# Draining of finished PSUM accumulators in the paced collection steps of the GNN edge kernel

A Trainium2 kernel in Tile, reviewed for correctness before it was run.

## The reference

~~~python
import numpy as np
import jax
import jax.numpy as jnp
def _softmax(x, axis=-1):
    return jax.nn.softmax(x, axis=axis)
def _gelu(x):
    return jax.nn.gelu(x, approximate=True)
def _silu(x):
    return jax.nn.silu(x)
def _sigmoid(x):
    return jax.nn.sigmoid(x)
def _layernorm(x, axis=-1, eps=1e-05):
    m = jnp.mean(x, axis=axis, keepdims=True)
    v = jnp.var(x, axis=axis, keepdims=True)
    return (x - m) / jnp.sqrt(v + eps)
def _scatter_add(tgt, idx, src, axis=0):
    return tgt.at[idx].add(src)
def _segment_sum(src, seg, n):
    return jax.ops.segment_sum(src, seg, n)
kernel_name = 'mk_gnn_preln_d1_gnn_r8_e6f850'
def setup_inputs(seed: int=0):
    np.random.seed(seed)
    _w = jnp.asarray
    def _rec_inputs():
        import jax
        import jax.numpy as jnp
        _gk = jax.random.key(seed)
        x = -0.000202 + 1 * jax.random.normal(jax.random.fold_in(_gk, 1), (12500, 128), jnp.float32)
        _s = jax.random.randint(jax.random.fold_in(_gk, 2), (200000,), 0, 12500, jnp.int32)
        _d = jax.random.randint(jax.random.fold_in(_gk, 3), (200000,), 0, 12500, jnp.int32)
        _loop = jnp.arange(12500, dtype=jnp.int32)
        src = jnp.concatenate([_s, _d, _loop])
        dst = jnp.concatenate([_d, _s, _loop])
        _o = jnp.argsort(dst, stable=True)
        src = src[_o]
        dst = dst[_o]
        edge_attr_20 = -8.62073e-06 + 0.999901 * jax.random.normal(jax.random.fold_in(_gk, 12), (412500, 20), jnp.float32)
        edge_weight = jax.random.uniform(jax.random.fold_in(_gk, 13), (412500,), jnp.float32, 0.0, 0.999999)
        return (x, src, dst, edge_attr_20, edge_weight)
    x, src, dst, edge_attr_20, edge_weight = _rec_inputs()
    def _L0_gnn_setup():
        import jax, jax.numpy as jnp
        import numpy as np
        N_ATOMS = 6250
        N_EDGES = 200000
        N_ATOM_BASIS = 128
        N_RBF = 20
        N_FILTERS = 128
        LOG2 = 0.6931471805599453
        def ssp(x):
            return jax.nn.softplus(x) - LOG2
        key = jax.random.key(seed)
        ks = jax.random.split(key, 16)
        x = jax.random.normal(ks[0], (N_ATOMS, N_ATOM_BASIS), dtype=jnp.float32)
        f_ij = jax.random.normal(ks[1], (N_EDGES, N_RBF), dtype=jnp.float32)
        rcut_ij = jax.random.uniform(ks[2], (N_EDGES,), dtype=jnp.float32)
        idx_i = jnp.sort(jax.random.randint(ks[3], (N_EDGES,), 0, N_ATOMS))
        idx_j = jax.random.randint(ks[4], (N_EDGES,), 0, N_ATOMS)
        s = lambda fi: 1.0 / np.sqrt(fi)
        W_in2f = jax.random.normal(ks[5], (N_ATOM_BASIS, N_FILTERS), dtype=jnp.float32) * s(N_ATOM_BASIS)
        W_f1 = jax.random.normal(ks[6], (N_RBF, N_FILTERS), dtype=jnp.float32) * s(N_RBF)
        b_f1 = jnp.zeros((N_FILTERS,), dtype=jnp.float32)
        W_f2 = jax.random.normal(ks[7], (N_FILTERS, N_FILTERS), dtype=jnp.float32) * s(N_FILTERS)
        b_f2 = jnp.zeros((N_FILTERS,), dtype=jnp.float32)
        W_o1 = jax.random.normal(ks[8], (N_FILTERS, N_ATOM_BASIS), dtype=jnp.float32) * s(N_FILTERS)
        b_o1 = jnp.zeros((N_ATOM_BASIS,), dtype=jnp.float32)
        W_o2 = jax.random.normal(ks[9], (N_ATOM_BASIS, N_ATOM_BASIS), dtype=jnp.float32) * s(N_ATOM_BASIS)
        b_o2 = jnp.zeros((N_ATOM_BASIS,), dtype=jnp.float32)
        return {'x': x, 'f_ij': f_ij, 'rcut_ij': rcut_ij, 'idx_i': idx_i, 'idx_j': idx_j, 'W_in2f': W_in2f, 'W_f1': W_f1, 'b_f1': b_f1, 'W_f2': W_f2, 'b_f2': b_f2, 'W_o1': W_o1, 'b_o1': b_o1, 'W_o2': W_o2, 'b_o2': b_o2}
    _L0_gnn_all = _L0_gnn_setup()
    _L0_gnn_in = {k: v for k, v in _L0_gnn_all.items() if k in ('W_in2f', 'W_f1', 'b_f1', 'W_f2', 'b_f2', 'W_o1', 'b_o1', 'W_o2', 'b_o2')}
    del _L0_gnn_all
    return {'x': x, 'src': src, 'dst': dst, 'edge_attr_20': edge_attr_20, 'edge_weight': edge_weight, 'L0_gnn_W_in2f': _L0_gnn_in['W_in2f'], 'L0_gnn_W_f1': _L0_gnn_in['W_f1'], 'L0_gnn_b_f1': _L0_gnn_in['b_f1'], 'L0_gnn_W_f2': _L0_gnn_in['W_f2'], 'L0_gnn_b_f2': _L0_gnn_in['b_f2'], 'L0_gnn_W_o1': _L0_gnn_in['W_o1'], 'L0_gnn_b_o1': _L0_gnn_in['b_o1'], 'L0_gnn_W_o2': _L0_gnn_in['W_o2'], 'L0_gnn_b_o2': _L0_gnn_in['b_o2']}
def reference(x, src, dst, edge_attr_20, edge_weight, L0_gnn_W_in2f, L0_gnn_W_f1, L0_gnn_b_f1, L0_gnn_W_f2, L0_gnn_b_f2, L0_gnn_W_o1, L0_gnn_b_o1, L0_gnn_W_o2, L0_gnn_b_o2):
    import jax
    import jax.numpy as jnp
    def _L0_gnn_ref(x, f_ij, rcut_ij, idx_i, idx_j, W_in2f, W_f1, b_f1, W_f2, b_f2, W_o1, b_o1, W_o2, b_o2):
        import jax, jax.numpy as jnp
        import numpy as np
        N_ATOMS = 6250
        N_EDGES = 200000
        N_ATOM_BASIS = 128
        N_RBF = 20
        N_FILTERS = 128
        LOG2 = 0.6931471805599453
        def ssp(x):
            return jax.nn.softplus(x) - LOG2
        h = x @ W_in2f
        Wij = ssp(f_ij @ W_f1 + b_f1) @ W_f2 + b_f2
        Wij = Wij * rcut_ij[:, None]
        x_ij = h[idx_j] * Wij
        agg = jax.ops.segment_sum(x_ij, idx_i, num_segments=h.shape[0])
        out = ssp(agg @ W_o1 + b_o1) @ W_o2 + b_o2
        return out
    h = jnp.maximum(_layernorm(x, axis=-1), 0.0)
    x = x + _L0_gnn_ref(h, edge_attr_20, edge_weight, src, dst, L0_gnn_W_in2f, L0_gnn_W_f1, L0_gnn_b_f1, L0_gnn_W_f2, L0_gnn_b_f2, L0_gnn_W_o1, L0_gnn_b_o1, L0_gnn_W_o2, L0_gnn_b_o2)
    return x
~~~

## The kernel before

This version deadlocked:

~~~text
DeadlockException: Deadlock detected!
Tile acc_32367 (needed by I-32368, InstMatmult from kernel.py::813) is waiting for a slot of tag 'acc' (without tag= or offset=, a tile's tag is its name) of pool 'psum' (bufs=1); all of that tag's slots are held by acc_32024.
Tile to_32384 (needed by I-32385, InstTensorTensor from kernel.py::793) is waiting for a slot of tag 'to' (without tag= or offset=, a tile's tag is its name) of pool 'edge' (bufs=5); all of that tag's slots are held by to_32252, to_32308, to_32310, to_32312, to_32382.
Tile m_32378 (needed by I-32379, InstDMACopy from kernel.py::781) is waiting for a slot of tag 'm' (without tag= or offset=, a tile's tag is its name) of pool 'edge' (bufs=7); all of that tag's slots are held by m_32125, m_32189, m_32191, m_32250, m_32302, m_32304, m_32306.
If the tiles on a line above must be live at the same time, raise bufs= for their tag or give some of them another tag.
  line 1214, in kernel: with tile.TileContext(nc) as tc:
~~~

Parts that the change does not touch are left out, as marked.

~~~python
from contextlib import ExitStack
import concourse.bass as bass
import concourse.tile as tile
from concourse import mybir
from concourse.ap import dram_disjoint_views
from concourse.masks import make_identity
from concourse._compat import with_exitstack
F32 = mybir.dt.float32
BF16 = mybir.dt.bfloat16
F16 = mybir.dt.float16
I32 = mybir.dt.int32
AF = mybir.ActivationFunctionType
ALU = mybir.AluOpType
PSUM = bass.MemoryType.PSUM
P = 128
TG = 16
CH = 512
NCHUNK = TG * P // CH
QT = CH // P
SEGS = (88, 44, 30, 14, 14, 8, 4)
XK = 300
RW = P + 1
VIEWS = 16
BG = 8
ZR = 8
ZN = 1
WR = 42
PK = 2
HOLD = 16
BACK = 16
UT = 6
BIG = float(1 << 11)
EPS = 1e-5
FIRST = 64
NEAR = 2 * P
# ... lines 36 to 58 left out
):
    nc = tc.nc
    N, D = x.shape
    NG = f_t.shape[0]
    RBF = w_f1.shape[0]
    NT = NG * TG
    assert D == P and src_t.shape == (P, NT)
    NTILE = ceil_div(N, P)
    SUMT = ceil_div(N + P, P)
    parts = next(n for n in range(3, SUMT + 1) if SUMT % n == 0)
    const = ctx.enter_context(tc.tile_pool(name="const", bufs=1))
    NBLK = NTILE
    NFLAG = 6 * len(SEGS) + 9
    QB = QT * NBLK
    assert sum(SEGS) == NG
    NCH = ceil_div(n_edges, CH)
    class Segment:
        def __init__(self, k):
            self.g0 = sum(SEGS[:k])
            self.c0 = self.g0 * NCHUNK
            self.c1 = min((self.g0 + SEGS[k]) * NCHUNK, NCH)
            own = [c * CH * N // n_edges for c in (self.c0, self.c1)]
            self.b0 = max(0, own[0] - P // 2) // (P * BG) * BG
# ... lines 82 to 97 left out
    def sbuf(name, shape, dtype=F32):
        return const.tile(shape, dtype, name=name)
    def spread(t, n):
        return t[:, None, :].to_broadcast([t.shape[0], n, P])
    QN = QT * P
    NQ = ceil_div(N, QN)
    NC = NG * NCHUNK
    NPART = ceil_div(NC, P)
    WP = 3 * WR
# ... lines 107 to 139 left out
    ln = ctx.enter_context(tc.tile_pool(name="ln", bufs=2))
    state = ctx.enter_context(tc.tile_pool(name="state", bufs=1))
    early_room = state.tile([P, NTILE * P], F32, name="early_room", tag="agg")
# ... lines 143 to 149 left out
    NP = NC // PK
# ... lines 151 to 156 left out
    def load_x(q):
        n = min(QT, NTILE - q * QT)
        full = min(n, N // P - q * QT)
        xb = ln.tile([P, QT, P], F32, name="xb")
# ... lines 161 to 195 left out
    def relative(k):
        n = parts_c[k][1]
        d0 = ln.tile([P, 1], F32, name="d0")
# ... lines 199 to 203 left out
    def ranges(psum):
        ends = ln.tile([P, 2, NPART], F32, name="ends", bufs=1)
# ... lines 206 to 214 left out
        worst = ln.tile([P, 1], F32, name="worst_rel", bufs=1)
        nc.vector.tensor_reduce(worst, ends, axis=mybir.AxisListType.XY, op=ALU.max)
        nbad = psum.tile([P, QT, P], F32, name="nbad", tag="acc")[:1, 0, :1]
# ... lines 218 to 258 left out
    def biases(psum):
        nc.vector.tensor_scalar(nbf1, bf1, -1.0, None, op0=ALU.mult)
        b12 = psum.tile([P, QT, P], F32, name="b12", tag="acc")[:, 0, :]
# ... lines 262 to 268 left out
    def late_biases(psum):
        nc.vector.tensor_scalar(nbo1, bo1, -1.0, None, op0=ALU.mult)
        b12 = psum.tile([P, QT, P], F32, name="b12_out", tag="acc")[:, 0, :]
# ... lines 272 to 275 left out
    def make_h(q, psum):
# ... lines 277 to 282 left out
        st = ln.tile([P, QT, 6], F32, name="st")
        mv = ln.tile([P, QT, 2], F32, name="mv")
# ... lines 285 to 287 left out
        rs = ln.tile([P, QT], F32, name="rs")
# ... lines 289 to 291 left out
        ve = ln.tile([P, QT], F32, name="ve")
        nc.vector.tensor_scalar(ve[:, :n], mv[:, :n, 1], EPS, -0.5, op0=ALU.add, op1=ALU.mult)
        r2 = ln.tile([P, QT], F32, name="r2")
# ... lines 295 to 302 left out
        xps = psum.tile([P, QT, P], F32, name="xps", tag="acc")
        for i in range(n):
            nc.tensor.transpose(xps[:, i, :], xb[:, i, :], ident)
        xT = ln.tile([P, QT, P], F32, name="xT")
        nc.scalar.activation(xT[:, :n, :], xps[:, :n, :], AF.Relu)
        yield
        hps = psum.tile([P, QT, P], F32, name="hps", tag="acc")
        for i in range(n):
            nc.tensor.matmul(hps[:, i, :], xT[:, i, :], win, start=True, stop=True)
        hb = ln.tile([P, QT, 3, P], BF16, name="hb")
# ... lines 313 to 362 left out
    def finish(t0, n, sT, quad, psum, z, xo=None, bank=("v", 3)):
        pieces = x_pieces(t0, n)
        if xo is None:
            xo = quad.tile([P, QT, P], F32, name="xo", bufs=6)
# ... lines 367 to 370 left out
        a_n = quad.tile([P, 2, CH], F32, name="a_out", tag="a", bufs=2)[:, 0, :n * P]
        r_n = quad.tile([P, 2, CH], F32, name="r_out", tag="r", bufs=3)[:, 0, :n * P]
# ... lines 373 to 377 left out
        v = psum.tile([P, QT, P], F32, name="v_out", tag=bank[0], bufs=bank[1])
# ... lines 379 to 387 left out
    def anyway(edge, quad, psum):
        none = edge.tile([P, SUMT // parts * P], F32, name="none", bufs=1)
# ... lines 390 to 393 left out
        with tc.For_i(0, NG, 1) as g:
            f = edge.tile([P, CH], F32, name="f")
# ... lines 396 to 399 left out
            for name, t in (("src", src_t), ("dst", dst_t)):
                e = edge.tile([P, TG], I32, name=name)
                nc.sync.dma_start(e, t[:, bass.ds(g * TG, TG)])
                ends.append(e)
            rcut = edge.tile([P, TG], F32, name="rcut")
            nc.sync.dma_start(rcut, rcut_t[:, bass.ds(g * TG, TG)])
            src = edge.tile([P, TG], F32, name="src_f")
            nc.vector.tensor_copy(src, ends[0])
            a = edge.tile([P, NCHUNK, CH], F32, name="a")
            r = edge.tile([P, NCHUNK, CH], F32, name="r")
            for c in range(NCHUNK):
                z = psum.tile([P, 2, CH], F32, name="z")[:, 0, :]
# ... lines 412 to 415 left out
            count = edge.tile([P, TG], F32, name="count")
            other = edge.tile([P, TG], F32, name="other")
            row = edge.tile([P, TG], I32, name="row")
            for t in range(TG):
                c, i = divmod(t, QT)
                nodes = psum.tile([P, P], F32, name="nodes")
                nc.tensor.transpose(nodes, src[:, t:t + 1].to_broadcast([P, P]), ident)
                same = quad.tile([P, P], F32, name="same")
                nc.vector.tensor_scalar(same, nodes, src[:, t:t + 1], rcut[:, t:t + 1],
                                        op0=ALU.is_equal, op1=ALU.mult)
                mark = quad.tile([P, P], F32, name="mark")
# ... lines 427 to 435 left out
                near = quad.tile([P, 3, P], BF16, name="near")
# ... lines 437 to 439 left out
                v = psum.tile([P, P], F32, name="v", bufs=3)
                nc.tensor.matmul(v, r[:, c, i * P:(i + 1) * P], wf2, start=True, stop=True)
                hg = quad.tile([P, P], F32, name="hg")
                nc.vector.tensor_add(hg, near[:, 1, :], near[:, 2, :])
                nc.vector.tensor_add(hg, hg, near[:, 0, :])
                m = quad.tile([P, P], F32, name="m")
                nc.vector.tensor_add(m, v, bf2)
                nc.vector.tensor_mul(m, m, hg)
                acc = psum.tile([P, P], F32, name="acc")
                nc.tensor.matmul(acc, same, m, start=True, stop=True)
                o = quad.tile([P, P], F32, name="o")
# ... lines 451 to 454 left out
        for t0 in range(0, NTILE, QT):
            n = min(QT, NTILE - t0)
            o = quad.tile([P, QT, P], F32, name="s_out")
            nc.sync.dma_start(o[:, :n, :], sums[t0 * P:(t0 + n) * P, :].rearrange("(c p) f -> p c f", p=P))
            tps = psum.tile([P, QT, P], F32, name="t_out", tag="nodes")
            for i in range(n):
                nc.tensor.transpose(tps[:, i, :], o[:, i, :], ident)
            sT = quad.tile([P, QT, P], F32, name="sT")
            nc.scalar.activation(sT[:, :n, :], tps[:, :n, :], AF.Copy)
            z = psum.tile([P, 2, CH], F32, name="z_out", tag="z")[:, 0, :]
            for _ in finish(t0, n, sT[:, :n, :].rearrange("p c f -> p (c f)"), quad, psum, z):
                pass
    with tc.tile_pool(name="edge", bufs=2) as edge, tc.tile_pool(
        name="quad", bufs=3
    ) as quad, tc.tile_pool(name="psum", bufs=1, space=PSUM) as psum, tc.tile_pool(name="state_ps", bufs=1, space=PSUM) as state_ps:
        NB = 2
        SB = 8
        kept = {}
        free = state_ps.tile([P, CH], F32, name="free")[:, :QB]
        free_v = free.rearrange("p (t b) -> p t b", b=NBLK)
        numbers = state_ps.tile([P, CH], F32, name="numbers")
# ... lines 476 to 503 left out
        def behind(inst, k, i):
            if k - BACK >= 0:
                tc.add_manual_dep(inst.ins, puts[(k - BACK) * QT + i],
# ... lines 507 to 509 left out
        class Group:
            def __init__(self, g):
                self.g = g
                self.seg = next(s for s in segs if s.g0 * NCHUNK <= g * NCHUNK < s.c1)
                self.n = min(NCHUNK, NCH - g * NCHUNK)
                if g % NB == 0:
                    f = edge.tile([P, NB, CH], F32, name="f")
# ... lines 517 to 520 left out
                if i % SB == 0:
                    w = min(SB, ceil_div(self.seg.c1, NCHUNK) - g) * TG
                    cols = slice(g * TG, g * TG + w)
                    src_i = edge.tile([P, SB * TG], I32, name="src_i")
                    nc.sync.dma_start(src_i[:, :w], src_t[:, cols])
                    rcut = edge.tile([P, SB * TG], F32, name="rcut")
# ... lines 527 to 532 left out
                self.rel = edge.tile([WP, NCHUNK, CH], BF16, name="rel", bufs=4)
# ... lines 534 to 539 left out
            def rows(self, c):
# ... lines 541 to 557 left out
                self.near[c] = edge.tile([WP, P], BF16, name="near", bufs=8)
# ... lines 559 to 563 left out
            def edges(self):
                if len(self.cols) == 3:
                    w, src_i, _ = self.cols
                    part = edge.tile([P, SB * TG], I32, name="part")
                    nc.vector.tensor_scalar(part[:, :w], src_i[:, :w], 7, None,
                                            op0=ALU.logical_shift_right)
                    blk = edge.tile([P, SB * TG], F32, name="blk")
# ... lines 571 to 573 left out
                    place = edge.tile([P, SB * TG], F32, name="place")
# ... lines 575 to 577 left out
            def starts(self):
                if len(self.cols) == 5:
                    w, blk = self.cols[0], self.cols[3]
                    seg = self.seg
                    row = edge.tile([P, 2, SB * TG], F32, name="row_of")
# ... lines 583 to 591 left out
                    start = edge.tile([P, SB * TG], F32, name="start")
# ... lines 593 to 603 left out
            def hidden(self, c):
                z = psum.tile([P, 2, CH], F32, name="z")
# ... lines 606 to 612 left out
            def hidden_log(self, c):
                z = self.pair[c]
                a = quad.tile([P, 2, CH], F32, name="a", bufs=2)
# ... lines 616 to 619 left out
            def half_log(self, k):
                if k == 0:
                    self.half = self.pair[0], quad.tile([P, 2, CH], F32, name="a", bufs=2)
# ... lines 623 to 625 left out
            def half_end(self, k):
                if k == 0:
                    self.pair[0] = quad.tile([P, 2, CH], F32, name="r")
# ... lines 629 to 631 left out
            def hidden_end(self, c):
                z, a = self.pair[c]
                r = quad.tile([P, 2, CH], F32, name="r")
                nc.vector.scalar_tensor_tensor(r, z, nbf1, a, op0=ALU.max, op1=ALU.add)
                self.pair[c] = r
            def blocks(self, c):
                inb = quad.tile([P, QT, NBLK], F16, name="inb")
# ... lines 639 to 643 left out
            def rank(self, c):
                seg = self.seg
                if c == 0:
                    self.top = edge.tile([P, TG], F32, name="top")
                    self.slot = edge.tile([P, TG], I32, name="slot", bufs=8)
# ... lines 649 to 687 left out
            def used(self):
                used = state.tile([1, QT, NBLK], F32, name="used")
                nc.vector.tensor_copy(used.rearrange("p t b -> p (t b)"), free[0:1, :])
                return used
            def limit(self, k, op, bound, used):
                ext = state.tile([1, 1], F32, name="ext")
# ... lines 694 to 696 left out
            def window(self, c):
                at = quad.tile([WP, CH], BF16, name="at")
# ... lines 699 to 701 left out
            def bias(self, c):
                v = psum.tile([P, QT, P], F32, name="v", bufs=3)
# ... lines 704 to 723 left out
            def picked(self, c, ps):
                hg = quad.tile([P, QT, P], F32, name="hg")
# ... lines 726 to 730 left out
            def message(self, c, v, hg):
                o = quad.tile([P, QT, RW], F32, name="o", bufs=BACK)
# ... lines 733 to 735 left out
            def scatter(self, c, after=None):
                views = self.seg.views
                o = self.o.pop(c)
                for i in range(QT):
# ... lines 740 to 747 left out
                    if i == 0 and after is not None:
                        tc.add_manual_dep(
# ... lines 750 to 753 left out
                    if i == 0 and self.g * NCHUNK + c == self.seg.cleared:
                        for name in self.seg.clears:
                            tc.add_manual_dep(
                                put.ins, name,
                                mybir.DependencyInfo(mybir.DependencyClass.Sync,
                                                     mybir.DependencyReason.DATA),
                                reason="cleared slots")
        class Collect:
            def __init__(self, seg):
                self.seg = seg
                self.units = []
                b = 0
                while b < NBLK:
                    T = seg.tiles(b)
                    n = next(n for n in (4, 2, 1) if n == 1 or n * T <= UT and b % n == 0
                             and b + n <= NBLK and seg.tiles(b + n - 1) == T)
                    k = ceil_div(T, UT)
                    cuts = [T * i // k for i in range(k + 1)]
                    self.units += [(b, n, t0, t1 - t0) for t0, t1 in zip(cuts, cuts[1:])]
                    b += n
                self.m, self.to, self.acc, self.done = {}, {}, {}, []
            def load(self, u):
                if u >= len(self.units):
                    return
                b, nb, t0, nt = self.units[u]
                T, r = self.seg.tiles(b), self.seg.row(b)
                m = edge.tile([P, UT, RW], F32, name="m", bufs=7)
                nc.sync.dma_start(
                    m[:, :nb * nt, :].rearrange("p (b t) f -> p b (t f)", b=nb),
                    self.seg.table[r:r + nb * T * P, :]
                    .rearrange("(b p t) f -> p b t f", p=P, t=T)[:, :, t0:t0 + nt, :]
                    .rearrange("p b t f -> p b (t f)"))
                self.m[u] = m
            def compare(self, u, engine=nc.vector):
                _, nb, _, nt = self.units[u]
                n = nb * nt
                to = edge.tile([P, UT, P], F32, name="to", bufs=5)
                m = self.m[u]
                if engine is nc.vector:
                    nc.vector.tensor_tensor(to[:, :n, :],
                                            count_ps[:, None, :].to_broadcast([P, n, P]),
                                            m[:, :n, P:].to_broadcast([P, n, P]),
                                            op=ALU.is_equal)
                else:
                    for j in range(n):
                        engine.tensor_scalar(to[:, j, :], places, m[:, j, P:], None,
                                             op0=ALU.is_equal)
                self.to[u] = to
            def add(self, u):
                b0, nb, t0, nt = self.units[u]
                m, to = self.m.pop(u), self.to.pop(u)
                for j in range(nb * nt):
                    b, t = b0 + j // nt, t0 + j % nt
                    i = b % QT
                    if i == 0 and t == 0:
                        banks = BANKS if "rest" in kept else BANKS[:1]
                        tag, bufs = banks[b // QT % len(banks)]
                        self.acc[b // QT] = psum.tile([P, QT, P], F32, name="acc", tag=tag,
                                                      bufs=bufs)
                    nc.tensor.matmul(self.acc[b // QT][:, i, :], m[:, j, :P], to[:, j, :],
                                     start=t == 0, stop=t == self.seg.tiles(b) - 1)
                    if t == self.seg.tiles(b) - 1 and (i == QT - 1 or b == NBLK - 1):
                        self.done.append(b)
                        owed.append(self)
            def ends(self, u):
                b0, nb, t0, nt = self.units[u]
                b = b0 + nb - 1
                return t0 + nt == self.seg.tiles(b) and (b % QT == QT - 1 or b == NBLK - 1)
            def keep(self):
                for b in self.done:
                    b0 = b // QT * QT
                    acc = self.acc.pop(b // QT)
                    if "agg" not in kept:
                        kept["agg"] = state.tile([P, NBLK, P], F32, name="agg")
                    sums_b = kept["agg"][:, b0:b + 1, :]
                    if self.seg is segs[0]:
                        nc.scalar.activation(sums_b, acc[:, :b + 1 - b0, :], AF.Copy)
                    else:
                        nc.vector.tensor_add(sums_b, sums_b, acc[:, :b + 1 - b0, :])
                self.done = []
        BANKS = [("acc", 1), ("v", 3)]
        groups = {}
        NEXT = table_of.index(1) - 1
        LG, LW, LR, LZ = 12, 6, 6, 4
        DELAY, BEYOND = BACK + 1, 20
        HEAD = (0, 2, 4)
        def of(k):
            return groups[k // NCHUNK], k % NCHUNK
        hgs, ats, vs, bs = {}, {}, {}, {}
        summed = []
        owed = []
        made = {}
        def part(name, upto, make):
            for j in range(made.get(name, -1) + 1, min(upto, NCH - 1) + 1):
                make(*of(j))
                made[name] = j
        def pairs(make):
            return lambda g, c: None if c % 2 else make(g, c)
        def rows(g, c):
            g.rows(c)
        def blocks(g, c):
            if c == 0:
                g.columns()
            g.blocks(c)
        def hidden(g, c):
            g.hidden(c)
        def hidden_log(g, c):
            g.hidden_log(c)
        def hidden_end(g, c):
            g.hidden_end(c)
        def window(g, c):
            g.window(c)
            ats[g.g * NCHUNK + c] = g.at_w
        def group(j):
            if j not in groups and j < NG:
                groups[j] = Group(j)
        def ranks(j):
            if 0 <= j < NCH:
                g, c = of(j)
                g.rank(c)
                yield
                g.rank_end(c)
        tops, ps = [], {}
        waiting = []
        LAG, PACED = 1, 24
        def step(k, units=()):
            def has(j):
                return 0 <= j < NCH
            for j in range(max(groups) + 1, min(k + LG, 2 * k + 8) // NCHUNK + 1):
                group(j)
            part("rows", min(k + LW, 2 * k + 5, NEXT if k < NEXT - 3 else NCH), rows)
            for c, u in units:
                c.load(u + AHEAD)
            def message(k):
                g, c = of(k)
                g.message(c, vs.pop(k), hgs.pop(k))
                waiting.append(k)
                scatter(k)
            def scatter(k, after=None):
                while waiting and (waiting[0] < PACED or k >= NCH - PACED // 2
                                   or after is not None and waiting[0] <= k - LAG):
                    j = waiting.pop(0)
                    g, c = of(j)
                    g.scatter(c, after if j >= PACED and k < NCH - PACED // 2 else None)
            if k < NCH:
                for c, u in units:
                    c.compare(u)
            if k in vs:
                message(k)
            if not k:
                next(h[1])
            for r in tops:
                for _ in r:
                    pass
            tops.clear()
            def keep():
                for c in owed:
                    c.keep()
                owed.clear()
            if k < NCH or not units:
                keep()
            if has(k + 1):
                g, c = of(k + 1)
                hgs[k + 1] = g.picked(c, ps.pop(k + 1))
                if k + 1 not in vs:
                    vs[k + 1] = g.value(c, bs.pop(k + 1))
                    scatter(k, kept["v"])
            if k in HEAD:
                part("log", k + LZ - 1, pairs(hidden_log))
            if has(k + 2):
                g, c = of(k + 2)
                if k + 2 not in ps:
                    ps[k + 2] = psum.tile([P, QT, P], F32, name="picked", tag="v", bufs=3)
                g.pick(c, ats.pop(k + 2), ps[k + 2])
                if k + 2 > 0:
                    bs[k + 2] = g.bias(c)
            part("window", k + 3, window)
            if k not in HEAD:
                part("end", min(k + LZ - 2, made.get("log", -1)), pairs(hidden_end))
            part("blocks", min(k + LR + 1, 2 * k + 3), blocks)
            for c, u in units if k >= NCH else ():
                c.compare(u)
                keep()
            if 0 <= k < HEAD[-1]:
                message(k + 1)
            upto = max(made["rank"], min(k + LR, 2 * k + 3))
            ready = [ranks(j) for j in range(made["rank"] + 1, upto + 1)]
            made["rank"] = upto
            for r in ready[:-1]:
                for _ in r:
                    pass
            for r in ready[-1:]:
                next(r, None)
                tops.append(r)
            if k in HEAD:
                part("end", made["log"] - 1, pairs(hidden_end))
            elif k != -1:
                part("log", min(k + LZ - 1, made["hidden"]), pairs(hidden_log))
            if k not in HEAD[:-1]:
                part("hidden", k + LZ, pairs(hidden))
            for c, u in units:
                summed.append((c, u))
                while len(summed) > (2 if k < NCH - 1 else 1):
                    c, u = summed.pop(0)
                    c.add(u)
        zeros = {}
        units = {}
        collects = [Collect(seg) for seg in segs]
        AHEAD = 3
        clears = [(seg, d) for seg in segs for d in clear(seg)]
        due = [seg.cleared - 20 if seg is segs[0] else seg.c0 - 10 for seg in segs]
        todo = [sum(seg is s for s, _ in clears) for seg in segs]
        t0, i = 8, 0
        while i < len(segs):
            j = max(range(i, len(segs)), key=lambda j: sum(todo[i:j + 1]) / (due[j] - t0))
            n = sum(todo[i:j + 1])
            for m in range(n):
                zeros.setdefault(t0 + m * (due[j] - t0) // n, []).append(clears.pop(0))
            t0, i = due[j], j + 1
        at = [min(seg.c1 + DELAY, NCH) for seg in segs[:-1]]
        work = [sum(seg.tiles(b) for b in range(NBLK)) for seg in segs[:-1]]
        end = NCH + BEYOND
        rate = {}
        while len(rate) < len(at):
            n = len(at) - len(rate)
            j = max(range(n), key=lambda j: sum(work[j:n]) / (end - at[j]))
            for i in range(j, n):
                rate[i] = sum(work[j:n]) / (end - at[j])
            end = at[j]
        pos = 0.0
        todo = []
        for i, c in enumerate(collects[:-1]):
            for u, (_, nb, _, nt) in enumerate(c.units):
                pos = max(pos, at[i])
                todo.append((int(pos), c, u))
                pos += nb * nt / rate[i]
        i, k = 0, todo[0][0]
        units[k] = [todo[0][1:]]
        while i < len(todo):
            k += 1
            while i < len(todo) and todo[i][0] < k:
                if i + 1 < len(todo):
                    units.setdefault(k, []).append(todo[i + 1][1:])
                else:
                    units.setdefault(k, [])
                i += 1
                if todo[i - 1][1].ends(todo[i - 1][2]):
                    break
        def x_ahead(homes, engine, b):
            pending = []
            for q, xo in homes:
                n = min(QT, NTILE - q * QT)
                pieces = x_pieces(q * QT, n)
                x_load(xo, pieces)
                xs[q] = xo
                pending.append((xo, pieces))
                yield
                yield
                if len(pending) > 2:
                    x_bias(*pending.pop(0), engine, b)
            for w in pending:
                yield
                x_bias(*w, engine, b)
        def as_quad(t):
            return t.rearrange("p (c f) -> p c f", f=P)
        xs = {}
        NX = 8
        def early_homes():
            for q in range(NX):
                if q < 6:
                    yield q, ln.tile([P, QT, P], F32, name="xo", tag=("xb", "xT", "left")[q // 2],
                                     bufs=2)
                else:
                    t = ln.tile([P, QT, 3, P], BF16, name="xo", tag="hb", bufs=2)
                    yield q, as_quad(t.rearrange("p c k f -> p (c k f)")[:, :2 * CH].bitcast(F32))
        def late_homes():
            for q in range(NX, NX + 12, 2):
                if q < NX + 8:
                    t = edge.tile([P, NCHUNK, CH], BF16, name="xr", tag="rel", bufs=4)
                    t = t.rearrange("p c e -> p (c e)").bitcast(F32)
                else:
                    t = edge.tile([P, NB, CH], F32, name="xf", tag="f")
                    t = t.rearrange("p b e -> p (b e)")
                for i in range(2):
                    yield q + i, as_quad(t[:, i * CH:(i + 1) * CH])
            for q in range(NX + 12, NX + 14):
                yield q, quad.tile([P, QT, P], F32, name="xh", tag="hg")
            for q in range(NX + 14, NQ):
                t = quad.tile([P, QT, RW], F32, name="xm", tag="o", bufs=BACK)
                yield q, t[:, :, :P]
        def rest():
            first_load(1)
            part_load(1)
            late_loads()
            yield from bounds(1, nc.vector)
            shift(1)
            for k in range(1, NPART):
                relative(k)
                if k + 1 < NPART:
                    part_load(k + 1)
                yield
                yield
                rel_store(k)
                for _ in range(4):
                    yield
            yield from ranges(psum)
            late_biases(psum)
            nc.scalar.activation(bo2_ps, bo2, AF.Copy)
        def side():
            others = rest()
            for i in range(1000):
                if i % 9 == 0 and 2 + i // 9 < NQ:
                    quads.append(make_h(2 + i // 9, psum))
                for m in list(quads):
                    if next(m, 1):
                        quads.remove(m)
                if i >= 5 and next(others, 1) and not quads and 2 + i // 9 >= NQ:
                    return
                yield
        with tc.manual_schedule():
            constants()
            nc.scalar.activation(count_ps, places, AF.Copy)
            h = [make_h(q, psum) for q in range(2)]
            next(h[0])
            next(h[0])
            relative(0)
            shift(0)
            group(0)
            early[1] = load_x(1)
            next(h[0])
            groups[0].edges()
            next(h[0])
            part("hidden", 0, hidden)
            groups[0].blocks(0)
            made["blocks"] = 0
            next(h[0])
            groups[0].half_log(0)
            next(h[0])
            part("rows", 3, rows)
            biases(psum)
            bs[0] = groups[0].bias(0)
            groups[0].half_log(1)
            made["log"] = 0
            ready = ranks(0)
            next(ready)
            groups[0].starts()
            groups[0].half_end(0)
            part("window", 0, window)
            vs[0] = groups[0].value(0, bs.pop(0))
            next(ready, None)
            made["rank"] = 0
            groups[0].half_end(1)
            made["end"] = 0
            group(1)
            aside = side()
            x_early = x_ahead(early_homes(), nc.vector, bo2_ps)
            x_late = x_ahead(late_homes(), nc.gpsimd, bo2)
            for k in range(-3, max(NCH, max(units) + 1)):
                for seg, d in zeros.get(k, ()):
                    seg.clears.append(nc.sync.dma_start(*d).ins.name)
                now = units.get(k, ())
                for c, u in now:
                    if u == 0:
                        for i in range(AHEAD):
                            c.load(i)
                if k == NCH:
                    kept["rest"] = True
                step(k, now)
                if k >= 0:
                    for m in h:
                        next(m, None)
                if k > NEXT - 3:
                    next(aside, None)
                if k >= XK:
                    next(x_early, None)
            for c, u in summed:
                c.add(u)
            for c in owed:
                c.keep()
            owed.clear()
            worst = state.tile([1, 1], F32, name="worst")
            nc.vector.tensor_reduce(worst, bad, axis=mybir.AxisListType.X, op=ALU.max)
            nc.vector.tensor_copy(flag, worst)
            for _ in x_early:
                pass
            for _ in x_late:
                pass
            last = collects[-1]
            z = psum.tile([P, 2, CH], F32, name="z_out", tag="z")
            outs = []
            for q in range(NQ):
                n = min(QT, NTILE - q * QT)
                sT = kept["agg"][:, q * QT:q * QT + n, :].rearrange("p c f -> p (c f)")
                outs.append(finish(q * QT, n, sT, quad, psum, z[:, q % 2, :], xs[q]))
            def stages(q):
                for d in (1, 2, 3, 4, 5):
                    if 0 <= q - d < NQ:
                        next(outs[q - d], None)
            for u in range(5):
                last.load(u)
            last.compare(0)
            last.compare(1)
            q = 0
            for u in range(len(last.units)):
                last.load(u + 5)
# ... lines 1159 to 1163 left out
                if done:
                    now, last.done = last.done, done
                    last.keep()
                    last.done = now
                    stages(q)
                    q += 1
            last.keep()
            owed.clear()
            for q in range(q, NQ + 5):
                stages(q)
    missed = nc.values_load(flag[0:1, 0:1], min_val=0, max_val=P)
    with tc.If(missed > 0):
        with tc.tile_pool(name="any_e", bufs=2) as edge, tc.tile_pool(
            name="any_q", bufs=2
        ) as quad, tc.tile_pool(name="any_ps", bufs=1, space=PSUM) as psum:
            anyway(edge, quad, psum)
_WEIGHTS = ["W_in2f", "W_f1", "b_f1", "W_f2", "b_f2", "W_o1", "b_o1", "W_o2", "b_o2"]
def kernel(**inputs):
# ... lines 1182 to 1208 left out
    args = [
        nc.dram_tensor(f"in_{k}", a.shape, mybir.dt.from_np(a.dtype), kind="ExternalInput").ap()
        for k, a in arrays.items()
    ]
    args.append(nc.dram_tensor("out_0", x.shape, F32, kind="ExternalOutput").ap())
# ... lines 1214 to 1218 left out
~~~

## The change

The collection of scattered messages sums table tiles into one PSUM accumulator per four blocks, and runs its matmuls two units behind the compares so that TensorE need not wait for VectorE. While edge chunks are still being processed there is a single `acc` bank. A finished accumulator must therefore be moved to the SBUF sums before the next one starts. The change issues that move between units of the same step, just before each `add`, so that an accumulator that ends and one that starts can share a step.

~~~diff
--- before.py
+++ after.py
@@ -954,8 +954,10 @@
             for c, u in units:
                 summed.append((c, u))
                 while len(summed) > (2 if k < NCH - 1 else 1):
                     c, u = summed.pop(0)
+                    if k < NCH:
+                        keep()
                     c.add(u)
         zeros = {}
         units = {}
         collects = [Collect(seg) for seg in segs]
~~~

## The check

The check is the build for the chip, then a run in the instruction-level simulator with its race detector on. The run must end, and the outputs must be finite and agree with the reference within bounds. The ways it can end:

A. it passes
B. a data race: two accesses to the same memory (SBUF, PSUM or DRAM) that nothing orders, a PSUM bank conflict among them
C. a semaphore race: a wait that different increments can meet, or an increment or clear that is not ordered with a wait and can change what the wait sees
D. deadlock or hang: instructions wait on each other for ever, whether the build finds the cycle, the simulator stops, or the run times out
E. NaN or inf turns up in an output or on the way
F. wrong values: finite, but they differ from the reference by more than the check allows
G. a read of memory that was never written or still holds another tile's data, or an access out of bounds
H. the build refuses the kernel: no space, an operand or instruction that the hardware rules do not allow, or a check of the builder such as low-precision accumulation
I. the chip stops the program with an error

## The review, before the run

**The reported cycle.** `manual_schedule` keeps each engine in written order, and the report shows three stopped queues. TensorE waits for `acc`, VectorE for `to` and the DMA queue for `m`. A step added the last unit of a quad and then the first unit of the next. From the second segment on, the releasing `keep` is a `nc.vector.tensor_add`, and it stood behind the next step's compares. Those compares had run out of `to` slots.

**What the change closes.** `keep()` now precedes every `c.add(u)` for `k < NCH`. It reads matmuls already written and, once `kept["agg"]` exists, needs no new slot, so the next `acc` can be allocated. An empty `owed` makes it a no-op. `self.done` and `self.acc.pop` are consumed once, and columns `b0:b+1` are unchanged. No numeric change. Tile orders the matmul, the evacuation and bank reuse, so no PSUM collision is added.

**From `NCH` on.** `BANKS` rotates over one `acc` and three `v` slots, the lag is one, and picks have ended. A blocked compare there can wait for TensorE without holding it up. Safe.

**`m`, 7 slots.** Two lagging units, three ahead and n new ones make 5+n. With n=3 the eighth load waits for this step's first add. Nothing TensorE needs before that add comes from that load, so this is only a stall.

**`to`, 5 slots: the doubtful place.** All n compares of a step are written before its adds, and two units are still in `summed`. The need is 2+n, so n=3 fits exactly and n=4 does not. The planner's `ends` break fits a lag of one, where n=4 would need exactly five.

Can n reach 4? `Segment.tiles` is hidden, so these are estimates from `SEGS`:
- Non-own blocks would need about 16, 8, 6, 3, 3 and 2 tiles, with one more in a segment's own range because of self loops.
- That gives roughly 8.1 tiles per step for the first four segments and about 10 for the next two.
- The third segment's own blocks have a mean near 608+128=736 rows, so T=7, cut into units of 3 and 4 tiles. That is about 2.3 units per step.

The planner stops a step after one quad end, and the next step catches up. Let the end unit fall δ of a step before the step that takes it. The following units lie 0.49, 0.86, 1.35 and 1.72 steps after it. The next step takes all below 1+δ, which is four whenever δ>0.72.

`self.b0` rounds down to 8 blocks, so the own range is about 56 to 80, six quads. δ moves by about 0.44 per quad, so at least one lands there almost surely. Own blocks of the fifth segment (T=4, about 2.5 units per step) offer another chance.

**What n=4 does.** The held `to` tiles are Y, Z, A, B and C, and D's compare stops VectorE until Y is added at the end of the step. Before that add, TensorE must issue `g.pick` and `g.bias` for chunk k+2. Tag `v` has three slots, held at step entry by `vs[k]`, `ps[k+1]` and `bs[k+1]`. Even if `picked` frees one from another engine, the second new tile needs `message(k)` to release `vs[k]`. That multiply of PSUM by `hg` is almost certainly on VectorE, written after the compares. So VectorE waits for `add(Y)`, TensorE waits for `message(k)`, and the cycle closes. The new `keep()` comes too late in the step to help.

**Other places.** `kept["agg"]` and `early_room` share a tag as before. Scatter dependencies, flags, `x_ahead` homes and the fallback are untouched. No new uninitialised reads or shapes.

Least trust: `to` with `bufs=5` against a lag of two and a catch-up step of four units. What could save it is a `tiles` plan that never yields four.

A 0.27, B 0.02, C 0.01, D 0.64, E 0.01, F 0.02, G 0.01, H 0.01, I 0.01

Forecast: D.

## The result

The version deadlocked.

~~~text
DeadlockException: Deadlock detected!
Tile to_40969 (needed by I-40970, InstTensorTensor from kernel.py::793) is waiting for a slot of tag 'to' (without tag= or offset=, a tile's tag is its name) of pool 'edge' (bufs=5); all of that tag's slots are held by to_40845, to_40904, to_40963, to_40965, to_40967.
Tile m_40959 (needed by I-40960, InstDMACopy from kernel.py::781) is waiting for a slot of tag 'm' (without tag= or offset=, a tile's tag is its name) of pool 'edge' (bufs=7); all of that tag's slots are held by m_40717, m_40772, m_40774, m_40843, m_40902, m_40955, m_40957.
Tile v_41001 (needed by I-41002, InstActivation from kernel.py::704) is waiting for a slot of tag 'v' (without tag= or offset=, a tile's tag is its name) of pool 'psum' (bufs=3); all of that tag's slots are held by picked_40996, v_40877, v_40936.
If the tiles on a line above must be live at the same time, raise bufs= for their tag or give some of them another tag.
  line 1216, in kernel: with tile.TileContext(nc) as tc:
~~~

## The repair

A later version passed the same check. Against the failing version:

~~~diff
--- before.py
+++ after.py
@@ -639,19 +639,19 @@
                 nc.vector.tensor_tensor(
                     inb, count_ps[:, None, :NBLK].to_broadcast([P, QT, NBLK]),
                     self.blk[:, c * QT:(c + 1) * QT, None].to_broadcast([P, QT, NBLK]),
                     op=ALU.is_equal)
                 self.inb[c] = inb.rearrange("p t b -> p (t b)")
             def rank(self, c):
                 seg = self.seg
                 if c == 0:
                     self.top = edge.tile([P, TG], F32, name="top")
-                    self.slot = edge.tile([P, TG], I32, name="slot", bufs=8)
+                    self.slot = edge.tile([P, TG], I32, name="slot", bufs=7)
                 k = self.g * NCHUNK + c
                 if k > seg.c0:
                     self.pass_on()
                 if k == seg.cleared and k > seg.c0:
                     used = self.used()
                     self.limit(6 * len(segs), ALU.is_gt, seg.low, used[:, :, :NBLK - 1])
                     self.limit(6 * len(segs) + 1, ALU.is_gt, seg.low_last, used[:, :, NBLK - 1:])
                 nc.tensor.matmul(free, after, self.inb[c], start=k == seg.c0, stop=False,
                                  skip_group_check=True)
@@ -771,19 +771,19 @@
                     cuts = [T * i // k for i in range(k + 1)]
                     self.units += [(b, n, t0, t1 - t0) for t0, t1 in zip(cuts, cuts[1:])]
                     b += n
                 self.m, self.to, self.acc, self.done = {}, {}, {}, []
             def load(self, u):
                 if u >= len(self.units):
                     return
                 b, nb, t0, nt = self.units[u]
                 T, r = self.seg.tiles(b), self.seg.row(b)
-                m = edge.tile([P, UT, RW], F32, name="m", bufs=7)
+                m = edge.tile([P, UT, RW], F32, name="m", bufs=8)
                 nc.sync.dma_start(
                     m[:, :nb * nt, :].rearrange("p (b t) f -> p b (t f)", b=nb),
                     self.seg.table[r:r + nb * T * P, :]
                     .rearrange("(b p t) f -> p b t f", p=P, t=T)[:, :, t0:t0 + nt, :]
                     .rearrange("p b t f -> p b (t f)"))
                 self.m[u] = m
             def compare(self, u, engine=nc.vector):
                 _, nb, _, nt = self.units[u]
                 n = nb * nt
@@ -873,21 +873,29 @@
                 g.rank(c)
                 yield
                 g.rank_end(c)
         tops, ps = [], {}
         waiting = []
         LAG, PACED = 1, 24
         def step(k, units=()):
             def has(j):
                 return 0 <= j < NCH
+            def keep():
+                for c in owed:
+                    c.keep()
+                owed.clear()
             for j in range(max(groups) + 1, min(k + LG, 2 * k + 8) // NCHUNK + 1):
                 group(j)
             part("rows", min(k + LW, 2 * k + 5, NEXT if k < NEXT - 3 else NCH), rows)
+            while len(summed) + len(units) > 5:
+                keep()
+                c, u = summed.pop(0)
+                c.add(u)
             for c, u in units:
                 c.load(u + AHEAD)
             def message(k):
                 g, c = of(k)
                 g.message(c, vs.pop(k), hgs.pop(k))
                 waiting.append(k)
                 scatter(k)
             def scatter(k, after=None):
                 while waiting and (waiting[0] < PACED or k >= NCH - PACED // 2
@@ -900,22 +908,18 @@
                     c.compare(u)
             if k in vs:
                 message(k)
             if not k:
                 next(h[1])
             for r in tops:
                 for _ in r:
                     pass
             tops.clear()
-            def keep():
-                for c in owed:
-                    c.keep()
-                owed.clear()
             if k < NCH or not units:
                 keep()
             if has(k + 1):
                 g, c = of(k + 1)
                 hgs[k + 1] = g.picked(c, ps.pop(k + 1))
                 if k + 1 not in vs:
                     vs[k + 1] = g.value(c, bs.pop(k + 1))
                     scatter(k, kept["v"])
             if k in HEAD:
~~~

## Which parts matter

Each of these was run through the same check:

- the repair without its part at lines 780 to 780 (from `m = edge.tile([P, UT, RW], F32, name="m", bufs=7)`) of the failing version: passed the check
- the repair without its part at lines 909 to 912 (from `def keep():`) of the failing version: passed the check
- only the part of the repair at lines 780 to 780 (from `m = edge.tile([P, UT, RW], F32, name="m", bufs=7)`) of the failing version: was refused by the build ("ValueError: Not enough space for pool "quad" with 63.84375 kb per partition, max_allocated=0 in MemoryType.SB. There was 63.8125 kb per partition left /   Pool allocated at kernel.py:467 /   line 1217, in kernel: gnn_kernel(tc, *args, n_edges)")
- the repair without its part at lines 648 to 648 (from `self.slot = edge.tile([P, TG], I32, name="slot", bufs=8)`) of the failing version: was refused by the build ("ValueError: Not enough space for pool "quad" with 63.84375 kb per partition, max_allocated=0 in MemoryType.SB. There was 63.8125 kb per partition left /   Pool allocated at kernel.py:467 /   line 1221, in kernel: gnn_kernel(tc, *args, n_edges)")
- the repair without its part at lines 885 to 885 (from `for c, u in units:`) of the failing version: deadlocked ("DeadlockException: Deadlock detected! / Tile m_40961 (needed by I-40962, InstDMACopy from kernel.py::781) is waiting for a slot of tag 'm' (without tag= or offset=, a tile's tag is its name) of pool 'edge' (bufs=8); all of that tag's slots are held by m_40717, m_40772, m_40774, m_40843, m_40902, m_40955, m_40957, m_40959. / Tile to_40969 (needed by I-40970, InstTensorTensor from kernel.py::793) is waiting for a slot of tag 'to' (without tag= or offset=, a tile's tag is its name) of pool 'edge' (bufs=5); all of that tag's slots are held by to_40845, to_40")
- only the part of the repair at lines 648 to 648 (from `self.slot = edge.tile([P, TG], I32, name="slot", bufs=8)`) of the failing version: deadlocked, as before

## Why

**What ran out.** In `step`, for `k < NCH`, all loads and then all compares are written near its start. The adds that free their tiles stand at its end, where `while len(summed) > (2 if k < NCH - 1 else 1):` leaves two units over. A step of n units below `NCH` therefore needs 2+n `to` tiles at its last compare, against `bufs=5`. It fits at n=3 and fails at n=4.

**The step can be counted from the tile numbers.** A load or a vector compare takes one tile number and one instruction number, as in `m_40959` and `I-40960`.
- Loads: 40955, 40957, 40959 and 40961. The last appears as a waiter in the run without the part at line 885.
- Compares: 40963, 40965, 40967 and 40969, directly after the loads. So n=4.
- `to_40845` follows `m_40843`, and `to_40904` follows `m_40902`. The two steps before had one unit each, and both units were still in `summed`: 2+4=6 `to` tiles.
- `m` held two lagging units, three loaded ahead and two new loads, which is seven. The third load, `m_40959`, waits.

**Code order in step k, and who waits for whom.**
1. The load of `m_40959`. It waits for `m_40717`, which the first add of the step frees.
2. The compare into `to_40969` on VectorE. It waits for `to_40845`, which that same add frees.
3. `message(k)`, which takes `vs[k]`.
4. `g.picked`, then `g.pick` into `picked_40996`.
5. `g.bias` for chunk k+2. Its InstActivation at line 704 waits for a `v` slot. `bias` is called once per step, so `v_40877` is chunk k's and `v_40936` is chunk k+1's. The first is free only after item 3.
6. The new `keep()`, then the add.

The compare waits for the add at the end. ScalarE waits for `message(k)`, which is written after the compare. The deadlock shows that TensorE never reached the add. No `acc` line appears, so the add was not stopped for an accumulator slot. The report thus fits engines held to written order inside `tc.manual_schedule()`.

**The change under review.** Its early `keep()` answers the older report, whose `acc` wait is gone. It comes after all four compares, so it cannot free a `to` slot for them.

**What repairs it.** The loop `while len(summed) + len(units) > 5:` runs adds before the step's loads and compares. With 2+4, one add comes first, and 1+4=5 `to` tiles then fit. That add reads only `m` and `to` tiles written in earlier steps, and the `keep()` before it is also ahead of the compares. This cures the cycle. Without this part, with `m` at eight slots, the build deadlocked again with `to_40969` waiting.

**What has nothing to do with it.**
- `bufs=8` for `m`: the repair without it passed. After the early add, `m` needs 1+3+4=8, so with seven slots the fourth load waits; since that run passed, the wait is a stall and not a cycle.
- `slot` from 8 to 7: alone it deadlocked as before. It pays for `m`, since the refusal is short by 0.03125 kb and one `slot` buffer is 16×4=64 bytes.
- Deleting the old `def keep()`: leaving it in passed. The earlier definition is needed in Python because the new loop calls it; no run isolates it.

**Not settled.** The message does not name the instruction at which TensorE stood. One candidate is the `rank` matmul into `free`, if the `rank_end` drained through `tops` after `message(k)` reads `free`; that code is left out. The report also does not say which segment planned the 1, 1, 4 sequence. Raising `to` to six, or capping the planner at three units, was not run.

## On a chip

No program reaches a chip, because the exception is raised while the kernel is built, as `with tile.TileContext(nc) as tc:` closes. The same order under real waits would never finish: the Trainium skill's page on debugging hangs lists an unsatisfiable set of dependencies or semaphore waits as a cause of kernel-level hangs. No run above tried that.

## The review in hindsight

The review named the fault and chose D. The deciding step was the count "The need is 2+n, so n=3 fits exactly and n=4 does not", followed by the question whether the planner can yield four. It also traced the three `v` tiles to `vs[k]`, `ps[k+1]` and `bs[k+1]`, and saw that `message(k)` stands behind the compares. The tool's `to` holders match that. Its `v` holders match the review's case in which `picked` frees one slot: `picked_40996` is chunk k+2's and has taken it, and the second new tile waits.

Two details are weaker. "TensorE waits for `message(k)`" puts the `v` wait on TensorE, but the tool puts it on an InstActivation in `bias`. What held TensorE is not shown, so the link through TensorE that closes the cycle is not confirmed.

The δ estimate describes one short step and then a catch-up. The tile numbers show two steps of one unit before the step of four. The conclusion that four occurs was right, but that particular path and the third segment are not confirmed.

## What to carry to other kernels

When a loop writes all of a step's allocations before the instructions that free them, count the carried-over tiles plus the largest batch the planner can emit, and compare that with `bufs`. Curing a reported deadlock does not show that later steps are free of one: here the second report stands some 8,600 tile numbers further on, over another tag. A release helps only if its engine can reach it without waiting, directly or through other engines, for the instruction that it must release. Another slot for a tag that merely stalls does not break a cycle over another tag; here `m` at eight slots without the early add still deadlocked.
